# A change to a kernel

A Trainium2 kernel in raw Bass. Each change is traced through the code before it is run; then its result is given, and at the end why.

## The inputs

The reference program's inputs, by name, type and shape:

~~~text
x: float32 [4, 1024, 256]
ctx_1024: float32 [4, 64, 256]
mask_BxS2_bf0: bool [4, 64]
L0_attn_scaling: float32 [64]
L0_attn_qkv_w: float32 [1536, 256]
L0_attn_qkv_b: float32 [1536]
L0_attn_o_w: float32 [256, 1024]
L0_attn_o_b: float32 [256]
L0_xattn_Wq: float32 [256, 256]
L0_xattn_bq: float32 [256]
L0_xattn_Wkv: float32 [256, 512]
L0_xattn_bkv: float32 [512]
L0_xattn_Wout: float32 [256, 256]
L0_xattn_bout: float32 [256]
L0_ffn_signatures_raw: float32 [64, 256]
L0_ffn_knot_values: float32 [8]
L0_ffn_temperature: float32 [1]
L0_ffn_compress_w1: float32 [256, 64]
L0_ffn_compress_b1: float32 [64]
L0_ffn_compress_w2: float32 [64, 2]
L0_ffn_compress_b2: float32 [2]
L0_ffn_spline_w1: float32 [64, 2, 16]
L0_ffn_spline_b1: float32 [64, 16]
L0_ffn_spline_w2: float32 [64, 16, 1]
L0_ffn_spline_b2: float32 [64, 1]
L0_ffn_directions: float32 [64, 256]
L0_ffn_norm_gamma: float32 [256]
L0_ffn_norm_beta: float32 [256]
L0_ffn_output_scale: float32 [1]
~~~

## The kernel

This version passes the check below. Parts that the changes do not touch are left out, as marked.

~~~python
from contextlib import ExitStack
import concourse.bass as bass
import numpy as np
from concourse import mybir
F32 = mybir.dt.float32
F32R = mybir.dt.float32r
U8 = mybir.dt.uint8
ALU = mybir.AluOpType
ACT = mybir.ActivationFunctionType
AX = mybir.AxisListType
P = 128
B, SEQ, D = 4, 1024, 256
H, HD, KV = 16, 64, 4
CH = 512
NT = CH // P
# ... lines 16 to 21 left out
SC = 64
# ... lines 23 to 31 left out
EARLY_R, EARLY, LATE, ALONE = "early float32r", "early", "late", "alone"
COLUMNS = [("q_bias", PAIRS), ("k_bias", KV // 2), ("bq2", KC), ("bk2", KC), ("scaling", 1), ("cb1", 1)]
ROWS = [("v_bias", KV * HD), ("o_bias", D), ("bout2", D), ("gamma", D), ("beta", D), ("cb2", 2), ("knots", KNOTS),
        ("temperature", 1), ("out_scale", 1)]
ROWS_N = sum(n for _, n in ROWS)
INPUTS = [
    ("columns", (P, sum(n for _, n in COLUMNS))),
    ("rows", (1, sum(n for _, n in ROWS))),
    ("setup_rows", (1, D + HD)),
    ("x", (B * SEQ, D)),
    ("ctxT", (D, B * SC)),
    ("mask", (1, B * SC // 4)),
    ("qkv_wT", (D, (H + 2 * KV) * HD)),
    ("o_wT", (H * HD, D)),
    ("Wq", (D, D)),
    ("Wkv", (D, 2 * D)),
    ("Wout", (D, D)),
    ("sigT", (D, TILES)),
    ("cw1", (D, COMP)),
    ("cw2", (COMP, 2)),
    ("sw1", (TILES, 2 * GRID)),
    ("sb1", (TILES, GRID)),
    ("sw2", (TILES, GRID)),
    ("sb2", (TILES, 1)),
    ("directions", (TILES, D)),
    ("consts", (P, P + 16 + HB)),
# ... lines 58 to 64 stand in the diff
def chunk_of(job):
    return min(job, CHUNKS - 1)
def tiles_of(job):
    return NT if job < FIRST_HALF else NT // 2
def unit(u):
    t, p = divmod(u, PAIRS)
    return t, p, t // PER_BATCH, p // 2
NT_TIMES = "tiles"
SIGNALS = {
    "ones": {"ones": 1}, "minus_half": {"minus_half": 1}, "padding": {"padding": 6},
    "x_stats": {"bn_stats": NT, "moments": NT, "var_eps": 2, "rstd": 2}, "x_norm": {"normed": NT},
    "x_T": {"x_T": 1}, "x_split": {"xT_high": 1, "xT_low": 1},
    "scale_q": {"scaled": 1}, "split_q": {"weights_high": 1, "weights_low": 1}, "split_k": {"weights_high": 1, "weights_low": 1},
    "split_v": {"weights_high": 1, "weights_low": 1},
    "softplus": {"softplus": 16, "softplus_exp": 1, "softplus_ln": 1},
    "k_proj": {"k_proj": 1}, "k_split": {"k_full": 2}, "k_high": {"k_high": 1}, "k_low": {"k_low": 1},
    "v_proj": {"v_proj": 1}, "v_split": {"v_all": 1},
    "q_proj": {"q_proj": 1}, "q_split": {"q_high": 1, "q_low": 1},
    "max_d": {"max_d": 2, "relu": 1}, "max_s": {"max_s": 2, "row_max": 2},
    "max_rows": {"max_row": 32},
    "scores": {"key_scores": 2, "exp": 1}, "attend": {"attended": 2}, "raw_out": {"raw_out": 1},
    "add": {"prob_sum0": 1, "prob_sum1": 1},
    "sums": {"sums": 1}, "inv": {"ln_sum": 1, "inv_sum": 1}, "heads": {"heads_out": 1},
    "table_zero": {"table_zero": 1}, "bq2": {"bq2": 1}, "mask": {"mask_add": 2},
    "k2": {"k2": 1}, "k2T": {"k2T": 1}, "v2": {"v2": 1}, "v2_block": {"v2_block": 2},
    "sigs_a": {"sigs": 12}, "sigs_b": {"sigs": 3, "temp": 4},
    "out_proj": {"out_proj": 1}, "residual_bias": {"residual_bias": 1}, "x1": {"x1": 1, "bn_stats": 1},
    "stats": {"moments": NT_TIMES, "var_eps": 2, "rstd": 2}, "norm": {"normed": NT_TIMES},
    "norm_T": {"norm_T": 1}, "output_bias": {"output_bias": 1}, "norm_ev": {"normT": 1},
    "k2_block": {"k2_block": 2}, "q2": {"q2": 1}, "q2_ev": {"q2_done": 1},
    "scores2": {"scores2": 1}, "soft2": {"soft2": 3}, "exp2": {"exp2": 1}, "normal2": {"recip2": 2, "weights2": 1},
    "weights2T": {"weights2T": 1}, "p2T": {"p2T": 1}, "attended2": {"attended2": 1}, "out2": {"out2T": 1},
    "projected2": {"projected2": 1}, "x2": {"x2": 1, "bn_stats": 2},
    "route": {"route": 1}, "route_ev": {"route_done": 1}, "compress": {"compressed": 1}, "gelu": {"gelu": 1},
    "comp": {"comp": 1}, "tanh_a": {"tanh": 2}, "tanh_exp": {"tanh_exp": 1}, "tanh_b": {"tanh": 3},
    "cal_a": {"gate": 1}, "cal_exp": {"gate_exp": 1}, "cal_b": {"gate": 4}, "cal_d": {"gate": 1},
    "cal_e": {"knot": 4}, "cal_g": {"gate": 2}, "cal_h": {"knot": 2}, "first_max": {"pick": 5},
    "pick_tiles": {"picked": 1}, "tile_scores": {"tile_scores": 1}, "pick_one": {"picked": 1},
    "pickT": {"pickT": 1}, "pickT_ev": {"pickT_done": 1}, "gathered": {"gathered": 1},
    "gathered_ev": {"small": 1, "directions": 1}, "spline": {"spline": 4}, "mag": {"mag": 4},
    "y": {"y": 2, "bn_stats": 2}, "gamma": {"gamma": 1}, "beta": {"beta": 1}, "x3": {"x3": 1},
}
BANK_FREE = {
    "x_T": ("xT_low", "x_split", 0), "k_proj": ("k_full", "k_split", 0), "v_proj": ("v_all", "v_split", 0),
    "q_proj": ("q_low", "q_split", 0), "sums": ("ln_sum", "inv", 0),
    "k2": ("k2T", "k2T", 0), "v2": ("v2_block", "v2_block", 0), "out_proj": ("x1", "x1", 0),
    "norm_T": ("normT", "norm_ev", 0), "q2": ("q2_done", "q2_ev", 0), "scores2": ("soft2", "soft2", 0),
    "attended2": ("out2T", "out2", 0), "weights2T": ("p2T", "p2T", 0), "projected2": ("x2", "x2", 0),
    "route": ("route_done", "route_ev", 0), "compress": ("gelu", "gelu", 0), "comp": ("tanh", "tanh_a", 1),
    "pickT": ("pickT_done", "pickT_ev", 0), "gathered": ("directions", "gathered_ev", 0),
}
def signals_of(stage, key):
    if stage == "load":
        return {f"load_{key[0]}": 16}
    if stage == "load_x":
        return {"load_x_first" if key[0] == 1 else "load_x_in": 16}
    if stage == "k_diff":
        return {"k_diff": 3 if key[2] else 1}
    if stage == "k_swap":
        return {f"k_swap{key[1]}": 16 * 2}
    if stage == "max_swap":
        return {f"max_swap{key[1]}": 16 * 2}
    if stage in ("residual", "store"):
        return {f"{stage}{WORKSPACE[key[0]]}": 16}
    return {name: tiles_of(key[0]) if times == NT_TIMES else times for name, times in SIGNALS[stage].items()}
WORKSPACE = [""] * FIRST_HALF + ["_first", "_second"]
class Plan:
    def __init__(self):
        self.entries, self.seen = [], set()
        self.total, self.counts, self.so_far = {}, {}, {}
        self.rings = {"max": [0], "key": [3], "misc": [2, 6]}
        self.turn = {name: -1 for name in self.rings}
        self.holder, self.banks = {}, {}
    def put(self, stage, *key):
        entry = (stage, *key)
        assert entry not in self.seen, entry
        self.seen.add(entry)
        self.entries.append(entry)
        self.so_far[entry] = dict(self.total)
        for name, times in signals_of(stage, key).items():
            start = self.total.get(name, 0)
            self.total[name] = start + times
            self.counts[(name, *entry)] = (start, start + times)
    def take(self, ring, entry, n, freed):
        banks = self.rings[ring]
        self.turn[ring] = (self.turn[ring] + 1) % len(banks)
        at = banks[self.turn[ring]]
        self.banks[(entry, n)] = at, self.holder.get(at)
        self.holder[at] = freed
    def put_in_bank(self, stage, *key):
        signal, taker, behind = BANK_FREE[stage]
        self.put(stage, *key)
        self.take("misc", (stage, *key), 0, (signal, (taker, *key), behind))
def x_prep(plan, t):
# ... lines 159 to 163 left out
    yield EARLY
    for c in range(KC):
        plan.put_in_bank("x_T", t, c)
        yield LATE
        plan.put("x_split", t, c)
        if c < KC - 1:
            yield EARLY
    if t >= 2 and t % PER_BATCH == 0:
        plan.put("load_x", t + 1)
def k_projection(plan, b, half, c):
    plan.put_in_bank("k_proj", b, half, c)
    yield LATE
    plan.put("k_split", b, half, c)
    plan.put("k_diff", b, half, c)
    if c:
        plan.put("max_swap", b, half)
    yield LATE
    plan.put("k_high", b, half, c)
    yield LATE
    plan.put("k_low", b, half, c)
    plan.put("k_swap", b, half, c)
    if half and c and b < B - 1:
        plan.put("load_x", PER_BATCH * (b + 1))
def v_projection(plan, b, half, c):
    plan.put_in_bank("v_proj", b, half, c)
    yield LATE
    plan.put("v_split", b, half, c)
def q_projection(plan, u):
# ... lines 192 to 200 stand in the diff
    plan.put("inv", u)
    yield LATE
    plan.put("heads", u)
def setup(plan):
    yield LATE
    plan.put("bq2")
    plan.put("mask")
    yield EARLY
    for m in range(KC):
        plan.put_in_bank("k2", m)
        yield LATE
        plan.put("k2T", m)
        yield EARLY
    for b in range(B):
        plan.put_in_bank("v2", b)
        yield LATE
        plan.put("v2_block", b)
        yield EARLY if b < B - 1 else LATE
    plan.put("sigs_a")
    yield LATE
    plan.put("sigs_b")
def calibration(plan, j, which):
    plan.put("cal_a", j, which)
    yield EARLY
# ... lines 225 to 235 left out
def tail(plan, j):
    nt = tiles_of(j)
    plan.put("residual", j)
    yield EARLY
    for i in range(nt):
# ... lines 241 to 245 left out
        if i < nt - 1:
            yield EARLY
# ... lines 248 to 251 left out
    yield EARLY
# ... lines 253 to 259 left out
    yield EARLY
    if chunk_of(j) % PER_BATCH == 0:
        plan.put("k2_block", j)
    for m in range(KC):
# ... lines 264 to 266 left out
        yield EARLY
    count = KC * nt
    for n in range(count + 2):
# ... lines 270 to 280 left out
        if n < count:
            plan.put("soft2", j, n)
            yield EARLY
# ... lines 284 to 291 left out
        yield ALONE if n >= 2 and n % 2 == 0 and n < count else EARLY
    yield EARLY
    for pair in range(nt // 2):
# ... lines 295 to 297 left out
        yield EARLY if pair == 0 else LATE
# ... lines 299 to 302 left out
    yield EARLY
# ... lines 304 to 310 left out
    yield EARLY
# ... lines 312 to 316 left out
    yield EARLY
# ... lines 318 to 332 left out
    yield EARLY
# ... lines 334 to 336 left out
    yield EARLY
    for pair in range(nt // 2):
# ... lines 339 to 343 left out
        yield EARLY if pair < nt // 2 - 1 else LATE
# ... lines 345 to 357 left out
    plan.put("store", j)
class Lane:
    def __init__(self):
        self.work, self.wanted = [], {}
    def add(self, generator, phase=EARLY):
        self.work.append(generator)
        self.wanted[generator] = phase
    def go_on(self, at, phase):
        if at >= len(self.work) or self.wanted[self.work[at]] != phase:
# ... lines 367 to 369 left out
    def go_on_all(self, phase):
        return any([self.go_on(at, phase) for at in range(len(self.work))])
# ... lines 372 to 376 left out
def prologue(plan):
    for name in ("consts", "qkv_w", "columns", "setup_rows", "rows"):
        plan.put("load", name)
        if name == "consts":
            plan.put("load_x", 0)
            plan.put("load_x", 1)
# ... lines 383 to 406 left out
    for name in ("wkv", "ctxT", "mask", "sig", "wq2", "wout2", "cw1", "cw2", *TABLE_PARTS, "wo"):
        plan.put("load", name)
def work_at_steps():
    found = {}
    def at_step(step, lane, make, *args):
        found.setdefault(step, []).append((lane, make, args))
    period = PAIRS * KT
    for make, half, first in ((v_projection, 0, -3), (k_projection, 1, 2), (v_projection, 1, 6)):
        for c in range(PER_BATCH):
            at_step(first + c, "preps", make, 0, half, c)
    at_step(KT, "background", setup)
    for b in range(B - 1):
        start = b * PER_BATCH * period
        at_step(start + 2 * KT, "preps", x_prep, 2 * b + 2)
        at_step(start + 6 * KT, "preps", x_prep, 2 * b + 3)
        last = start + (PER_BATCH - 1) * period
        for half in range(2):
            for c in range(PER_BATCH):
                at_step(last + (4 * half + 4) * KT + 1 + 2 * c, "preps", k_projection, b + 1, half, c)
                at_step(last + (4 * half + 5) * KT + 2 + 2 * c, "preps", v_projection, b + 1, half, c)
    for t in range(CHUNKS - 1):
        at_step((t + 1) * period + FINISH_BEHIND + 1, "background", tail, t)
    return found
def attention(plan):
    units, preps, background = Lane(), Lane(), Lane()
    lanes = {"preps": preps, "background": background}
    extra = work_at_steps()
    for step in range(-Q_AHEAD, UNITS * KT + FINISH_BEHIND + 2):
# ... lines 435 to 441 stand in the diff
                units.add(make(plan, u), phase)
        for lane, make, args in extra.get(step, []):
            lanes[lane].add(make(plan, *args), EARLY_R if make in (k_projection, v_projection) else EARLY)
        crowded = units.go_on_all(EARLY_R)
        prepared = preps.go_on(0, EARLY_R)
        crowded = units.go_on_all(EARLY) or crowded
        prepared = prepared or preps.go_on(0, EARLY)
        if not prepared and not background.go_on(0, EARLY) and not crowded:
            background.go_on(0, ALONE)
        u, kt = unit_at(-PV_BEHIND)
        if u is not None:
            plan.put("attend", u, kt)
            if kt == KT - 1:
                plan.put("raw_out", u)
            if kt:
                plan.put("add", u, kt)
        units.go_on_all(LATE)
        preps.go_on(0, LATE)
        background.go_on(0, LATE)
        u, kt = unit_at(0)
        if u is not None:
            plan.put("scores", u, kt)
            plan.take("key", ("scores", u, kt), 0, ("exp", ("scores", u, kt), 0))
        u, i = unit_at(MAX_AHEAD)
        if u is not None:
# ... lines 467 to 472 stand in the diff
        for generator in lane.work:
            run(generator)
def last_tail(plan):
    plan.holder[4], plan.holder[1] = plan.holder[3], plan.holder[0]
    plan.holder[7] = "prob_sum0", ("add", UNITS - 1, KT - 1), 0
    plan.rings["misc"] = [2, 6, 7, 3, 4, 0, 1]
    halves = [tail(plan, FIRST_HALF), tail(plan, SECOND_HALF)]
    for _ in range(HALF_AHEAD):
        next(halves[0])
    while halves:
        halves = [half for half in halves if next(half, None) is not None]
class Workspace:
    def __init__(self, nt, first, allocate):
        self.nt, self.first = nt, first
        cols = nt * P
        def new(name, *shape):
            return allocate(name, [P, *shape])
        self.a = new("buf_a", nt, D)
        self.b = new("buf_b", nt, D)
        self.c = new("buf_c", KC, cols)
        self.d = new("buf_d", KC * cols)
        self.weights = [new(f"weights{i}", HB * SC) for i in range(2)]
        self.row_stat = new("row_stat", 3, HB)
        self.p2T = new("p2T", 4, 2 * P)
# ... lines 497 to 505 left out
        self.picked_by = flat[:, 2 * words:3 * words].rearrange("p (i c t) -> p i c t", i=nt, c=CL)
        self.hidden = flat[:, 3 * words:3 * words + 2 * nt * GRID].rearrange("p (a i n) -> p a i n", a=2, i=nt)
        self.steps_by = flat[:, 3 * words:4 * words].rearrange("p (n k) -> p n k", k=KNOTS)
        self.mag = new("mag", nt)
        self.stats = new("stats", nt, 6)
        self.moments = new("moments", nt, 2)
        self.rstd = new("rstd", 4, nt)
        self.directions = self.d[:, :].rearrange("p (i d) -> p i d", i=nt)
class Waits:
    def __init__(self, engine):
        self.engine, self.passed = engine, {}
    def wait_ge(self, semaphore, value):
        if value > self.passed.get(semaphore.name, 0):
            self.passed[semaphore.name] = value
            self.engine.wait_ge(semaphore, value)
def build(nc, ins, out):
    plan = Plan()
    prologue(plan)
    attention(plan)
    last_tail(plan)
    with ExitStack() as ctx:
        S = {name: ctx.enter_context(nc.semaphore(name)) for name in plan.total}
        def sb(name, shape, dtype=F32):
            return ctx.enter_context(nc.sbuf_tensor(name, shape, dtype))
        def psum(name):
            return ctx.enter_context(nc.psum_tensor(name, [P, 512], F32))
        def after(signal, stage, *key):
            assert stage in ("load", "load_x", "residual", "store", "k_diff", "k_swap", "max_swap") or signal in SIGNALS[stage], (signal, stage)
            return S[signal], plan.counts.get((signal, stage, *key), (0, 0))[1]
        def before(signal, stage, *key):
            return plan.counts[(signal, stage, *key)][0]
        def ahead_of(signal, stage, *key):
            return S[signal], plan.so_far[(stage, *key)].get(signal, 0)
        def loaded(name):
            return after(f"load_{name}", "load", name)
        names = ["misc0", "attended", "misc1", "running_sum"]
        max_scores = ctx.enter_context(nc.psum_tensor("max_scores", [P, 2, 512], F32))
        key_scores = ctx.enter_context(nc.psum_tensor("key_scores", [P, 2, 512], F32))
        banks = [max_scores[:, 0, :], max_scores[:, 1, :]] + [psum(name) for name in names]
        banks[3:3] = [key_scores[:, 0, :], key_scores[:, 1, :]]
        attended, running_sum = banks[5], banks[7]
        def bank(stage, *key, n=0):
            return banks[plan.banks[((stage, *key), n)][0]]
        def freed(stage, *key, n=0):
            held = plan.banks[((stage, *key), n)][1]
            if held is None:
                return S["ones"], 0
            signal, (taker, *its_key), behind = held
            semaphore, value = after(signal, taker, *its_key)
            return semaphore, value - behind
        consts = sb("consts_sb", [P, P + 16 + HB])
        ident = consts[:, 0:P]
        knot_row = consts[:, P:P + 8]
        rank_row = consts[:, P + 8:P + 16]
        head_block = consts[:, P + 16:P + 16 + HB]
        ones = sb("ones", [P, HD])
# ... lines 562 to 569 left out
        minus_half = sb("minus_half", [P, NT])
        wq_hl = sb("wq_hl", [P, 2, KC, H * HD], F32R)
        wk_hl = sb("wk_hl", [P, 2, KC, KV * HD], F32R)
        wv_hl = sb("wv_hl", [P, 2, KC, KV * HD], F32R)
        wo = sb("wo", [P, PAIRS, D])
        x_in = sb("x_in", [P, NT, D])
# ... lines 576 to 578 left out
        v_all = sb("v_all", [P, KT, KV * HD])
        q_high = [sb(f"q_high{i}", [P, CH], F32R) for i in range(3)]
        q_low = [sb(f"q_low{i}", [P, CH], F32R) for i in range(3)]
        shift_row = [sb(f"shift_row{i}", [P, CH], F32R) for i in range(2)]
        shift_ones = sb("shift_ones", [P, P], F32R)
        row_max = [sb(f"row_max{i}", [P, 2, NT]) for i in range(2)]
# ... lines 585 to 588 left out
        raw_out = sb("raw_out", [P, CH])
# ... lines 590 to 602 left out
        main = Workspace(NT, 0, sb)
# ... lines 604 to 619 left out
        halves = [Workspace(NT // 2, first, carve) for first in (0, NT // 2)]
        spaces = [main] * FIRST_HALF + halves
        staged = heads_out[:, :, :].rearrange("p a b -> p (a b)")[:, 0:KC * (H + 2 * KV) * HD]
        staged = staged.rearrange("p (c n) -> p c n", c=KC)
        setup_rows = main.b[:, 2:4, :].rearrange("p a b -> p (a b)")[:, 0:D + HD]
# ... lines 625 to 627 left out
        mask_words = main.b[:, 3, HD:2 * HD].bitcast(mybir.dt.uint32)
        mask_u8 = main.b[:, 3, HD:2 * HD].bitcast(U8)
# ... lines 630 to 633 left out
        def k_diff(c):
            return x_words[:, (1 - c) * CH:(2 - c) * CH]
        def rows_and_place(head, g):
            return slice(head * HD, (head + 1) * HD), 0 if g % 2 == head else 1
# ... lines 638 to 641 left out
        def x_loaded(t):
            return after("load_x_first" if t == 1 else "load_x_in", "load_x", t)
        def prob_slot(u, kt, head):
            return probs[(u * KT + kt) % len(probs)][:, head, :]
# ... lines 646 to 660 left out
        def _(sync):
            sp = Waits(sync)
            sources = {
# ... lines 664 to 666 left out
                "setup_rows": (setup_rows, ins["setup_rows"].broadcast_to([P, D + HD])),
                "rows": (rows_sb[:, :], ins["rows"].broadcast_to([P, ROWS_N])),
# ... lines 669 to 680 left out
            def load(name):
                if name == "wkv":
                    sp.wait_ge(*after("x_T", "x_T", 1, KC - 1))
                if name in ("mask", "sig"):
                    sp.wait_ge(*after("softplus", "softplus"))
                if name in TABLE_PARTS:
                    sp.wait_ge(*after("table_zero", "table_zero"))
                sync.dma_start(*sources[name]).then_inc(S[f"load_{name}"], 16)
            def load_x(t):
                rows = ins["x"][t * CH:(t + 1) * CH, :].rearrange("(i p) d -> p i d", p=P)
                if t >= 2 and t % PER_BATCH == 0:
                    sp.wait_ge(*after("k_low", "k_low", t // PER_BATCH - 1, 1, 1))
                elif t >= 2:
                    sp.wait_ge(*after("x_T", "x_T", t - 1, KC - 1))
                sync.dma_start(x_of(t)[:, :, :], rows).then_inc(S["load_x_first" if t == 1 else "load_x_in"], 16)
            def residual(j):
                rows = ins["x"][rows_of(j), :].rearrange("(i p) d -> p i d", p=P)
                if j == 0:
                    sp.wait_ge(*after("v2", "v2", B - 1))
                elif j < FIRST_HALF:
                    sp.wait_ge(*after("x3", "x3", j - 1, NT // 2 - 1))
                else:
                    sp.wait_ge(*after("sums", "sums", UNITS - 1))
                    sp.wait_ge(*after("store", "store", FIRST_HALF - 1))
                sync.dma_start(spaces[j].a[:, :, :], rows).then_inc(S[f"residual{WORKSPACE[j]}"], 16)
            def store(j):
                sp.wait_ge(*after("x3", "x3", j, tiles_of(j) // 2 - 1))
                rows = out[rows_of(j), :].rearrange("(i p) d -> p i d", p=P)
                sync.dma_start(rows, spaces[j].b[:, :, :]).then_inc(S[f"store{WORKSPACE[j]}"], 16)
            def swap(buffer, *at, signal):
                for here, there in ((0, HD), (HD, 0)):
                    sync.dma_start(buffer[(slice(there, there + HD), 1, *at)].bitcast(F32),
                                   buffer[(slice(here, here + HD), 0, *at)].bitcast(F32)).then_inc(S[signal], 16)
            def max_swap(b, half):
                sp.wait_ge(S["k_diff"], before("k_diff", "k_diff", b, half, 1) + 1)
                sp.wait_ge(*after("k_full", "k_split", b, half, 1))
                sp.wait_ge(*after("key_scores", "scores", last_unit(b, half), KT - 1))
                swap(k_max, half, slice(0, SEQ), signal=f"max_swap{half}")
            def k_swap(b, half, c):
                sp.wait_ge(*after("k_low", "k_low", b, half, c))
# ... lines 721 to 733 stand in the diff
                    stages[stage](*key)
            for j in (FIRST_HALF - 1, FIRST_HALF, SECOND_HALF):
                sp.wait_ge(*after(f"store{WORKSPACE[j]}", "store", j))
        @block.tensor
        def _(tensor):
            pe = Waits(tensor)
            def three_products(ps_out, lhs, rhs):
                terms = [(a, b, c) for c in range(KC) for a, b in ((0, 0), (0, 1), (1, 0))]
                for n, (a, b, c) in enumerate(terms):
                    done = tensor.matmul(ps_out, lhs(a, c), rhs(b, c), start=n == 0, stop=n == len(terms) - 1)
                return done
            def transposes(ps, src, nt, c):
                for i in range(nt):
                    done = tensor.transpose(ps[:, i * P:(i + 1) * P], src[:, i, c * P:(c + 1) * P], ident)
                return done
            def x_T(t, c):
                pe.wait_ge(*after("normed", "x_norm", t))
                pe.wait_ge(*freed("x_T", t, c))
                pe.wait_ge(*loaded("consts"))
                transposes(bank("x_T", t, c), x_of(t), NT, c).then_inc(S["x_T"])
            def k_proj(b, half, c):
                t = b * PER_BATCH + c
                buf = xT[t % 3]
                pe.wait_ge(*freed("k_proj", b, half, c))
# ... lines 758 to 761 left out
            def v_proj(b, half, c):
                t = b * PER_BATCH + c
                buf, ps, n = xT[t % 3], bank("v_proj", b, half, c), KV // 2 * HD
# ... lines 765 to 767 left out
                for i in range(NT):
# ... lines 769 to 780 left out
            def max_pair(u, i, first, signal):
                _, _, b, g = unit(u)
                pe.wait_ge(*after("q_high", "q_split", u))
                pe.wait_ge(*after(f"max_swap{g // 2}", "max_swap", b, g // 2))
                for head in range(2):
                    rows, place = rows_and_place(head, g)
                    tensor.matmul(max_scores[:, head, :], q_high[u % 3][rows, i * P:(i + 1) * P],
                                  k_max[rows, place, g // 2, first:first + 512], start=True, stop=True).then_inc(S[signal])
            def max_d(u, i):
                pe.wait_ge(*freed("max_d", u, i))
                max_pair(u, i, 0, "max_d")
            def max_s(u, i):
                pe.wait_ge(*freed("max_s", u, i))
                max_pair(u, i, 512, "max_s")
            def scores(u, kt):
                _, _, b, g = unit(u)
                half, keys = g // 2, slice(kt * P, (kt + 1) * P)
                high, low = q_high[u % 3], q_low[u % 3]
                pe.wait_ge(*freed("scores", u, kt))
                pe.wait_ge(*after("q_low", "q_split", u))
                pe.wait_ge(*after(f"k_swap{half}", "k_swap", b, half, 1))
                for part, q in ((0, high), (0, low), (1, high)):
                    for head in range(2):
                        rows, place = rows_and_place(head, g)
                        last = part == 1 and kt
                        done = tensor.matmul(key_scores[:, head, :], k_chain[rows, place, part, half, keys], q[rows, :],
                                             start=kt == 0 and part == 0 and q is high, stop=bool(last), skip_group_check=True)
# ... lines 808 to 818 stand in the diff
                for head in range(2):
                    pe.wait_ge(*after("exp", "scores", u, kt))
                    pe.wait_ge(*after("v_all", "v_split", b, g // 2, 0))
                    pe.wait_ge(*after("v_all", "v_split", b, g // 2, 1))
                    if kt == 0:
                        pe.wait_ge(*after("raw_out", "raw_out", u - 1))
                    tensor.matmul(attended[head * HD:(head + 1) * HD, :], v_all[:, kt, g * HD:(g + 1) * HD],
                                  prob_slot(u, kt, head), start=kt == 0,
                                  stop=kt == KT - 1).then_inc(S["attended"])
            def sums(u):
                ps = bank("sums", u)
                pe.wait_ge(*freed("sums", u))
                pe.wait_ge(*after("ones", "ones"))
                for head in range(2):
                    pe.wait_ge(*after(f"prob_sum{head}", "add", u, KT - 1))
                    done = tensor.matmul(ps[head * HD:(head + 1) * HD, :], ones[:, :], prob_sum[head][:, :],
                                         start=True, stop=True)
                done.then_inc(S["sums"])
            def k2(m):
                ps = bank("k2", m)
                pe.wait_ge(*freed("k2", m))
                pe.wait_ge(*loaded("wkv"))
                pe.wait_ge(*loaded("ctxT"))
                for c in range(KC):
# ... lines 843 to 853 left out
            def out_proj(j, i):
                t, ps = chunk_of(j), bank("out_proj", j, i)
                rows = slice((spaces[j].first + i) * P, (spaces[j].first + i + 1) * P)
                pe.wait_ge(*freed("out_proj", j, i))
                pe.wait_ge(*loaded("wo"))
                for p in range(PAIRS):
                    pe.wait_ge(*after("heads_out", "heads", t * PAIRS + p))
                    done = tensor.matmul(ps[:, 0:D], heads_out[:, p, rows], wo[:, p, :],
# ... lines 862 to 955 left out
            stages = {
                "x_T": x_T, "k_proj": k_proj, "v_proj": v_proj, "q_proj": q_proj, "max_d": max_d,
                "max_s": max_s,
                "scores": scores, "attend": attend, "sums": sums, "k2": k2, "v2": v2, "out_proj": out_proj,
# ... lines 960 to 967 left out
        def _(scalar):
# ... lines 969 to 971 left out
            def soft(k):
                return main.c[:, :, :].rearrange("p a b -> p (a b)")[:, k * (HD + 1):(k + 1) * (HD + 1)]
# ... lines 974 to 980 left out
            def norm(j, k):
                act.wait_ge(*after("rstd", "stats", j, k))
                if k == 1 and j:
                    act.wait_ge(*after("store", "store", min(j, FIRST_HALF) - 1))
# ... lines 985 to 1001 left out
            def k_split(b, half, c):
# ... lines 1003 to 1005 left out
                if c == 0:
# ... lines 1007 to 1010 left out
                    scalar.activation(k_diff(c)[:, 0:P], ps[:, 0:P], ACT.Identity, bias=bias).then_inc(S["k_full"])
                else:
                    act.wait_ge(*after("k_low", "k_low", b, half, 0))
                    scalar.activation(k_full(c), ps[:, :], ACT.Identity, bias=bias).then_inc(S["k_full"])
                    act.wait_ge(*after("key_scores", "scores", last_unit(b, half), KT - 1))
                    scalar.activation(k_max[:, 0, half, 512:SEQ], ps[:, :], ACT.Identity, bias=bias).then_inc(S["k_full"])
            def k_high(b, half, c):
                act.wait_ge(*after("k_full", "k_split", b, half, c))
                act.wait_ge(*after("k_diff", "k_diff", b, half, c))
                act.wait_ge(*after("key_scores", "scores", last_unit(b, half), KT - 1))
                scalar.activation(k_chain[:, 0, 0, half, c * CH:(c + 1) * CH], k_diff(c), ACT.Copy).then_inc(S["k_high"])
            def q_split(u):
# ... lines 1023 to 1025 left out
                act.wait_ge(*after("key_scores", "scores", u - 3, KT - 1))
                scalar.activation(q_high[u % 3][:, :], bank("q_proj", u)[:, :], ACT.Identity,
                                  bias=q_bias[:, p:p + 1]).then_inc(S["q_high"])
            def max_d(u, i):
                act.wait_ge(*after("max_d", "max_d", u, i))
                if i:
                    act.wait_ge(*after("row_max", "max_s", u, i - 1))
                else:
                    act.wait_ge(*after("row_max", "max_s", u - 1, NT - 1))
                scalar.activation(relu[:, :, :], max_scores[:, :, :], ACT.Relu).then_inc(S["relu"])
            def scores(u, kt):
                last_u, last_kt = prob_before(u, kt)
                act.wait_ge(*after("key_scores", "scores", u, kt))
                if last_u >= 0:
                    act.wait_ge(*after("attended", "attend", last_u, last_kt))
                    for head in range(2):
                        act.wait_ge(*after(f"prob_sum{head}", "add", last_u, max(last_kt, 1)))
                scalar.activation(probs[(u * KT + kt) % len(probs)][:, :, :], key_scores[:, :, :],
                                  ACT.Exp).then_inc(S["exp"])
            def raw_out_(u):
                act.wait_ge(*after("attended", "attend", u, KT - 1))
                act.wait_ge(*after("heads_out", "heads", u - 1))
                scalar.activation(raw_out[:, :], attended[:, :], ACT.Copy).then_inc(S["raw_out"])
# ... lines 1049 to 1070 left out
            def q2_ev(j, m):
# ... lines 1072 to 1074 left out
                if 1 <= j < FIRST_HALF:
                    act.wait_ge(*after("y", "y", j - 1, NT // 2 - 1))
# ... lines 1077 to 1082 left out
            def p2T(j, n):
# ... lines 1084 to 1087 left out
                elif 1 <= j < FIRST_HALF:
                    act.wait_ge(*after("gathered", "gathered", j - 1, NT - 1))
# ... lines 1090 to 1134 left out
            stages = {
                "x_norm": x_norm, "norm": norm, "x_split": x_split, "softplus": softplus, "k_split": k_split, "k_high": k_high, "q_split": q_split,
                "max_d": max_d, "scores": scores, "raw_out": raw_out_, "inv": inv, "k2T": k2T_, "norm_ev": norm_ev, "q2_ev": q2_ev,
# ... lines 1138 to 1145 left out
        def _(vector):
            dve = Waits(vector)
            def soft(k):
                return main.c[:, :, :].rearrange("p a b -> p (a b)")[:, k * (HD + 1):(k + 1) * (HD + 1)]
# ... lines 1150 to 1158 left out
            def x_stats(t):
                dve.wait_ge(*x_loaded(t))
                dve.wait_ge(*ahead_of("moments", "x_stats", t))
                bn_stats(main, x_of(t), range(NT))
# ... lines 1163 to 1176 left out
            def q_columns(part):
                return slice(0, 2 * P) if part == 0 else slice(2 * P, H * HD)
            def split_k():
                split_weights(wk_hl, H * HD, "split_k")
            def scale_q(part):
                columns = q_columns(part)
                wq = staged[:, :, columns].rearrange("p c (h d) -> p c h d", d=HD)
                dve.wait_ge(*loaded("qkv_w"))
                dve.wait_ge(*after("softplus", "softplus"))
                vector.tensor_tensor(wq, wq, soft(1)[:, 0:HD].unsqueeze(1).unsqueeze(1).broadcast_to([P, KC, wq.shape[2], HD]),
# ... lines 1187 to 1191 left out
            def split_v():
                split_weights(wv_hl, (H + KV) * HD, "split_v")
            def softplus():
# ... lines 1195 to 1197 left out
                vector.tensor_copy(scaling[:, 0:HD], main.b[:, 3, 0:HD]).then_inc(S["softplus"])
                dve.wait_ge(*loaded("columns"))
                vector.tensor_copy(scaling[:, HD:HD + 1], scaling_column).then_inc(S["softplus"])
# ... lines 1201 to 1222 left out
                vector.tensor_tensor(minus, minus, least, ALU.add).then_inc(S["softplus"])
                dve.wait_ge(S["softplus"], n + 13)
                vector.scalar_tensor_tensor(out=least, in0=scaling, scalar=0.0, in1=minus,
                                            op0=ALU.max, op1=ALU.add).then_inc(S["softplus"])
                dve.wait_ge(S["softplus"], n + 14)
                vector.tensor_scalar(minus, least, R_SOFTPLUS_0 / HD ** 0.5, None, ALU.mult).then_inc(S["softplus"])
                dve.wait_ge(S["softplus"], n + 15)
                vector.tensor_scalar(q_bias[:, :], q_bias[:, :], minus[:, HD:HD + 1], None, ALU.mult).then_inc(S["softplus"])
            def v_split(b, half, c):
                n = KV // 2 * HD
                dve.wait_ge(*after("v_proj", "v_proj", b, half, c))
                dve.wait_ge(*loaded("rows"))
                dve.wait_ge(*after("attended", "attend", (b * PER_BATCH - 1) * PAIRS + 4 * half + 3, KT - 1))
                vector.tensor_tensor(
                    v_all[:, c * NT:(c + 1) * NT, half * n:(half + 1) * n],
                    bank("v_proj", b, half, c)[:, :].rearrange("p (i n) -> p i n", i=NT),
                    v_bias[:, half * n:(half + 1) * n].unsqueeze(1).broadcast_to([P, NT, n]),
                    ALU.add).then_inc(S["v_all"])
            def q_split(u):
                _, p, _, _ = unit(u)
                dve.wait_ge(*after("q_high", "q_split", u))
                vector.scalar_tensor_tensor(
                    out=q_low[u % 3][:, :], in0=bank("q_proj", u)[:, :], scalar=q_bias[:, p:p + 1],
                    in1=q_high[u % 3][:, :].bitcast(F32), op0=ALU.add, op1=ALU.subtract).then_inc(S["q_low"])
# ... lines 1247 to 1253 stand in the diff
                        out=relu[:, head, :], in0=max_scores[:, head, :], in1=relu[:, head, :], scale=1.0, scalar=-3.4e38,
                        op0=ALU.add, op1=ALU.max,
                        accum_out=row_max[u % 2][:, head, i:i + 1]).then_inc(S["row_max"])
            def add(u, kt):
                probabilities = prob_slot(u, kt, 0)
                dve.wait_ge(*after("exp", "scores", u, kt))
                so_far = running_sum[:, :] if kt > 1 else prob_slot(u, 0, 0)
                total = running_sum[:, :] if kt < KT - 1 else prob_sum[0][:, :]
                if kt == 1:
                    dve.wait_ge(*after("prob_sum0", "add", u - 1, KT - 1))
                else:
                    dve.wait_ge(*after("prob_sum0", "add", u, kt - 1))
                if kt == KT - 1:
                    dve.wait_ge(*after("sums", "sums", u - 1))
                vector.tensor_tensor(total, so_far, probabilities, ALU.add).then_inc(S["prob_sum0"])
            def bq2_():
                dve.wait_ge(*loaded("columns"))
                vector.tensor_scalar(bq2[:, :], bq2[:, :], XHD ** -0.5, None, ALU.mult).then_inc(S["bq2"])
            def mask():
                n = before("mask_add", "mask")
                dve.wait_ge(*loaded("mask"))
                vector.tensor_copy(mask_add[:, :], mask_u8).then_inc(S["mask_add"])
                dve.wait_ge(S["mask_add"], n + 1)
                vector.tensor_scalar(mask_add[:, :], mask_add[:, :], -3e38, 3.0, ALU.mult, ALU.mult).then_inc(S["mask_add"])
            def v2_block_(b):
# ... lines 1279 to 1282 left out
                for hh in range(2):
                    rows = slice(hh * SC, (hh + 1) * SC)
                    vector.tensor_tensor(
                        v2_block[rows, b, :, hh, :], ps[rows, 0:D].rearrange("p (j a n) -> p j a n", a=2, n=XHD)[:, :, hh, :],
                        bv2[rows, :].rearrange("p (j a n) -> p j a n", a=2, n=XHD)[:, :, hh, :],
# ... lines 1288 to 1308 left out
            def sigs_b():
# ... lines 1310 to 1316 left out
                dve.wait_ge(*loaded("rows"))
# ... lines 1318 to 1336 left out
            def soft2(j, n):
# ... lines 1338 to 1351 left out
                elif 1 <= j < FIRST_HALF:
                    dve.wait_ge(*after("weights2T", "weights2T", j - 1, KC * NT - 2 + n))
# ... lines 1354 to 1372 left out
            def tanh_a(j):
                nt, comp, base = tiles_of(j), spaces[j].comp, before("tanh", "tanh_a", j)
                dve.wait_ge(*after("comp", "comp", j))
                dve.wait_ge(*loaded("rows"))
# ... lines 1377 to 1463 left out
            stages = {
                "ones": ones_, "x_stats": x_stats, "x_split": x_split, "split_k": split_k,
                "split_q": split_q, "split_v": split_v, "softplus": softplus, "scale_q": scale_q, "v_split": v_split,
                "q_split": q_split, "max_s": max_s, "add": add, "bq2": bq2_, "mask": mask,
# ... lines 1468 to 1476 left out
        def _(gpsimd):
# ... lines 1478 to 1480 left out
            def padding():
                zeroed = [shift_row[0][:, :].bitcast(F32), shift_row[1][:, :].bitcast(F32),
                          shift_ones[:, :].bitcast(F32), v2_block[:, :, :, :, :]]
# ... lines 1484 to 1486 left out
                for n, row in enumerate((0, HD)):
                    pool.wait_ge(S["padding"], len(zeroed) + n)
                    gpsimd.memset(shift_ones[row:row + 1, :].bitcast(F32), -1.0).then_inc(S["padding"])
# ... lines 1490 to 1509 left out
            def k_diff_(b, half, c):
                base, keys, last = before("k_diff", "k_diff", b, half, c), k_full(c), CH - P
                pool.wait_ge(*after("k_full", "k_split", b, half, c))
                if c == 0:
                    gpsimd.tensor_tensor(k_diff(c)[:, P:CH], keys[:, P:CH], keys[:, 0:last], ALU.subtract).then_inc(S["k_diff"])
                else:
                    pool.wait_ge(*after("key_scores", "scores", last_unit(b, half), KT - 1))
                    gpsimd.tensor_tensor(k_max[:, 0, half, 0:512], k_full(0), keys, ALU.subtract).then_inc(S["k_diff"])
                    pool.wait_ge(S["k_diff"], base + 1)
                    gpsimd.tensor_tensor(k_diff(c)[:, 0:P], keys[:, 0:P], k_full(0)[:, last:CH], ALU.subtract).then_inc(S["k_diff"])
                    pool.wait_ge(S["k_diff"], base + 2)
                    gpsimd.tensor_tensor(k_diff(c)[:, P:CH], keys[:, P:CH], keys[:, 0:last], ALU.subtract).then_inc(S["k_diff"])
            def k_low(b, half, c):
                cols = slice(c * CH, (c + 1) * CH)
                pool.wait_ge(*after("k_high", "k_high", b, half, c))
                gpsimd.tensor_tensor(k_chain[:, 0, 1, half, cols], k_diff(c), k_chain[:, 0, 0, half, cols].bitcast(F32),
                                     ALU.subtract).then_inc(S["k_low"])
            def add(u, kt):
                probabilities = prob_slot(u, kt, 1)
                pool.wait_ge(*after("exp", "scores", u, kt))
# ... lines 1530 to 1537 left out
            def heads(u):
                t, p, _, _ = unit(u)
                pool.wait_ge(*after("raw_out", "raw_out", u))
                pool.wait_ge(*after("inv_sum", "inv", u))
                pool.wait_ge(*after("out_proj", "out_proj", t - 1, NT - 1))
                pool.wait_ge(*after("weights_low", "split_v"))
                gpsimd.tensor_tensor(heads_out[:, p, :], raw_out[:, :], inv_sum[:, :], ALU.mult).then_inc(S["heads_out"])
# ... lines 1545 to 1548 left out
            def residual_bias(j, pair):
                pool.wait_ge(*after(f"residual{WORKSPACE[j]}", "residual", j))
                pool.wait_ge(*loaded("rows"))
# ... lines 1552 to 1555 left out
            def k2_block_(j):
                b = chunk_of(j) // PER_BATCH
                pool.wait_ge(*after("k2T", "k2T", KC - 1))
                pool.wait_ge(*after("attended2", "attended2", j - 1, KC * NT - 2))
# ... lines 1560 to 1622 left out
            stages = {
                "minus_half": (minus_half_, "minus_half"), "padding": (padding, "padding"),
                "table_zero": (table_zero, "table_zero"), "x_stats": (x_stats, "rstd"), "stats": (stats, "rstd"),
                "k_diff": (k_diff_, "k_diff"), "k_low": (k_low, "k_low"), "add": (add, "prob_sum1"), "heads": (heads, "heads_out"),
# ... lines 1627 to 1632 left out
            for stage, *key in plan.entries:
                if stage in stages:
                    pool.wait_ge(*previous)
                    make, signal = stages[stage]
                    make(*key)
                    previous = after(signal, stage, *key)
def kernel(**inputs):
# ... lines 1640 to 1649 left out
    arrays = {
# ... lines 1651 to 1653 left out
        "columns": np.concatenate([
            qkv_b[0:H * HD].reshape(PAIRS, P).T, qkv_b[H * HD:(H + KV) * HD].reshape(KV // 2, P).T,
            a["L0_xattn_bq"].reshape(KC, P).T, a["L0_xattn_bkv"][0:D].reshape(KC, P).T,
            np.tile(a["L0_attn_scaling"], 2).reshape(P, 1), np.tile(a["L0_ffn_compress_b1"], 2).reshape(P, 1)], axis=1),
        "rows": np.concatenate([
            qkv_b[(H + KV) * HD:], a["L0_attn_o_b"], a["L0_xattn_bout"], a["L0_ffn_norm_gamma"],
            a["L0_ffn_norm_beta"], a["L0_ffn_compress_b2"], a["L0_ffn_knot_values"], a["L0_ffn_temperature"],
            a["L0_ffn_output_scale"]]).reshape(1, ROWS_N),
        "setup_rows": np.concatenate([a["L0_xattn_bkv"][D:], a["L0_attn_scaling"]]).reshape(1, D + HD),
# ... lines 1663 to 1679 left out
    for name, shape in INPUTS:
        array = np.ascontiguousarray(arrays[name])
        assert array.shape == shape, (name, array.shape)
        in_map[f"in_{name}"] = array
        ins[name] = nc.dram_tensor(f"in_{name}", shape, mybir.dt.from_np(array.dtype), kind="ExternalInput").ap()
# ... lines 1685 to 1688 left out
~~~

## The check

Each version is built for the chip and then run in the instruction-level simulator with its race detector on. The run must end, and the outputs must be finite and agree with the reference within bounds. A version can fail by a data race, a semaphore race, a deadlock, NaN or inf, wrong values, a read of memory that it has not written, or a refusal by the build. The simulator fills memory that was never written with NaN and refuses most reads of bytes that still belong to an earlier tile.

## Change 1, to the kernel above

~~~diff
--- before.py
+++ after.py
@@ -58,7 +58,7 @@
 ]
 TABLE_PARTS = {"sw1": (0, 2 * GRID), "sb1": (2 * GRID, GRID), "sw2": (3 * GRID, GRID), "sb2": (4 * GRID, 1),
                "directions": (SMALL, D)}
-Q_AHEAD, MAX_AHEAD, SHIFT_AHEAD, PV_BEHIND, FINISH_BEHIND = 14, 11, 4, 2, 4
+Q_AHEAD, MAX_AHEAD, PV_BEHIND, FINISH_BEHIND = 14, 11, 2, 4
 HALF_AHEAD = 5
 FIRST_HALF, SECOND_HALF = CHUNKS - 1, CHUNKS
 JOBS = CHUNKS + 1
@@ -192,9 +192,6 @@
     plan.put_in_bank("q_proj", u)
     yield LATE
     plan.put("q_split", u)
-def shift(plan, u):
-    plan.put("max_rows", u)
-    yield
 def finish(plan, u):
     plan.put_in_bank("sums", u)
     yield LATE
@@ -435,7 +432,7 @@
         def unit_at(offset):
             u, r = divmod(step + offset, KT)
             return (u, r) if 0 <= u < UNITS else (None, r)
-        for offset, make, phase in ((Q_AHEAD, q_projection, EARLY_R), (SHIFT_AHEAD, shift, EARLY),
+        for offset, make, phase in ((Q_AHEAD, q_projection, EARLY_R),
                                     (-(KT - 1) - FINISH_BEHIND, finish, EARLY)):
             u, r = unit_at(offset)
             if u is not None and r == 0:
@@ -467,6 +464,8 @@
             stage, taken = (("max_d", "relu"), ("max_s", "row_max"))[i % 2]
             plan.put(stage, u, i // 2)
             plan.take("max", (stage, u, i // 2), 0, (taken, (stage, u, i // 2), 0))
+            if i % 2:
+                plan.put("max_rows", u, i // 2)
         for lane in (units, preps, background):
             lane.tidy()
     for lane in (preps, background):
@@ -721,13 +720,13 @@
                 sp.wait_ge(*after("k_high", "k_high", b, half, c))
                 sp.wait_ge(*after("key_scores", "scores", last_unit(b, half), KT - 1))
                 swap(k_chain, slice(0, 2), half, slice(c * CH, (c + 1) * CH), signal=f"k_swap{half}")
-            def max_rows(u):
-                sp.wait_ge(*after("row_max", "max_s", u, NT - 1))
+            def max_rows(u, i):
+                sp.wait_ge(*after("row_max", "max_s", u, i))
                 sp.wait_ge(*after("key_scores", "scores", u - 2, 0))
                 sp.wait_ge(*after("padding", "padding"))
                 for head in range(2):
-                    row = shift_row[u % 2][head * HD:head * HD + 1, :].bitcast(F32)
-                    sync.dma_start(row, row_max[u % 2][:, head, :]).then_inc(S["max_row"], 16)
+                    row = shift_row[u % 2][head * HD:head * HD + 1, i * P:(i + 1) * P].bitcast(F32)
+                    sync.dma_start(row, row_max[u % 2][:, head, i:i + 1]).then_inc(S["max_row"], 16)
             stages = {"load": load, "load_x": load_x, "k_swap": k_swap, "max_rows": max_rows, "max_swap": max_swap, "residual": residual, "store": store}
             for stage, *key in plan.entries:
                 if stage in stages:
@@ -808,11 +807,11 @@
                         if last:
                             done.then_inc(S["key_scores"])
                 if kt == 0:
-                    pe.wait_ge(*after("max_row", "max_rows", u))
+                    pe.wait_ge(*after("max_row", "max_rows", u, NT - 1))
                     pe.wait_ge(*after("padding", "padding"))
                     for head in range(2):
                         rows = slice(head * HD, (head + 1) * HD)
-                        tensor.matmul(key_scores[:, head, :], shift_ones[rows, :], shift_row[u % 2][rows, :].rearrange("k (p i) -> k i p", i=NT),
+                        tensor.matmul(key_scores[:, head, :], shift_ones[rows, :], shift_row[u % 2][rows, :],
                                       start=False, stop=True, skip_group_check=True).then_inc(S["key_scores"])
             def attend(u, kt):
                 _, _, b, g = unit(u)
@@ -1247,7 +1246,7 @@
             def max_s(u, i):
                 done = before("max_s", "max_s", u, i)
                 dve.wait_ge(*after("relu", "max_d", u, i))
-                dve.wait_ge(*after("max_row", "max_rows", u - 2))
+                dve.wait_ge(*after("max_row", "max_rows", u - 2, NT - 1))
                 for head in range(2):
                     dve.wait_ge(S["max_s"], done + head + 1)
                     vector.tensor_tensor_reduce(
~~~

### Trace

1. Hunks in order.
- Constants: `SHIFT_AHEAD` is removed; `MAX_AHEAD` stays 11.
- Plan: the `shift` generator goes.
- Attention loop: its tuple entry goes. After each `max_s` put (odd `i`) comes `plan.put("max_rows", u, i // 2)`. This is one entry per query tile, four per unit instead of one.
- SP: `max_rows(u, i)` moves one column of `row_max[u % 2]` per head into 128 columns of `shift_row[u % 2]`, incrementing `max_row`.
- PE: the wait in `scores` at kt 0 takes key `(u, NT - 1)`, and the moving operand is `shift_row` without the rearrange.
- DVE: the wait in `max_s` takes key `(u - 2, NT - 1)`.

2. Layout. Before, the DMA wrote p-major, so position p*4+i held `row_max[p, head, i]`, and the view `"k (p i) -> k i p"` put query i*128+p in order. Now trip i writes positions i*128 to i*128+127 with p running. Trip 0 fills 0–127, trip 2 fills 256–383 and trip 3 fills 384–511. The plain slice therefore reads query i*128+p, which matches `q_high[u % 3][rows, i * P:(i + 1) * P]` in `max_pair`. The order of values is right.

3. Operands. Each DMA now moves 128 elements: destination [1,128], source [128,1], 4 bytes per partition. The source takes partitions through dim 0 and the destination is one row, so the Trainium skill's rule on partitions for SBUF-side DMA patterns is kept. The element counts agree. The new moving operand has 64 rows by 512 fp32 columns and one bank of output, which is legal. Unwritten rows other than 0 and 64 are zeroed by `padding`, on which both SP and PE wait.

4. Counts. `SIGNALS` gives `max_row` 32 per entry, and `max_rows` issues two DMAs of 16, so each entry adds exactly 32. Unit u now covers 128u to 128u+128. Entry (0,0) runs 0→32, (0,3) 96→128, (5,3) 736→768 and (6,0) 768→800. `after("max_row", "max_rows", u, NT - 1)` gives 128(u+1). For negative units the lookup returns 0. The totals are consistent.

5. Could SP now block in a cycle? `max_rows(u, i)` waits for `row_max` of `max_s(u, i)`, put just before it, and for `key_scores` of `scores(u - 2, 0)`, put at step 8(u-2). Entry (u,0) is put at step 8u-10, later than 8u-16. Its waits all point to earlier plan entries. The first entry, (0,0), at step -10, follows the prologue loads in the SP order; the padding put is in lines left out, and the wait for it existed before. No cycle appears in the printed lines.

6. Reuse of buffers. `max_rows(u, 0)` overwrites columns of `shift_row[u % 2]` last read by `scores(u-2, 0)`. At kt 0 the two increments of `key_scores` come from the shift matmuls themselves (`last` is 0 for kt 0), so the wait covers that read. Writes to `row_max[u % 2]` by unit u column i while SP reads column i-1 are on different bytes. Against unit u-2, DVE waits for 128(u-1). These hold if the semaphore values mean what the waits take them to mean, which the next step tests.

7. Can a later unit's DMA fill the count that PE waits for? Placement by the loop: `max_s(u, i)` is at step 8u-11+2i+1.
- (u,3) falls on step 8u-4.
- (u+1,0) falls on step 8(u+1)-10 = 8u-2.
- `scores(u, 0)` falls on step 8u.

For u=5, entry (5,3) is at step 36, entry (6,0) at 38, and PE's wait for 768 at step 40. The DMAs of (6,0) are therefore issued ahead of that wait in the plan.

What holds (6,0) back? Its lines are `sp.wait_ge(*after("row_max", "max_s", u, i))`, which needs `max_s(6, 0)`; `after("key_scores", "scores", u - 2, 0)`, which is `scores(4, 0)` at step 32; and padding. None of these requires the `max_row` DMAs of (5,3) to have landed.

8. Could the chain behind `max_s(6, 0)` imply it indirectly? DVE's `max_s(6, 0)` waits for `after("max_row", "max_rows", u - 2, NT - 1)`, which is unit 4's total, 640. PE's matmuls for it wait for `q_high`, `max_swap` and the freed bank, whose releases are `relu` and `row_max`. Earlier on PE, the last kt 0 wait was in `scores(4, 0)`, again 640. ACT's `max_d` waits for `row_max` of the preceding tile. Nothing reaches 768, and SP itself never waits on `max_row`. So the two DMAs of (5,3) and the two of (6,0) can be in flight together on one semaphore.

9. Does queue order on SP save it? The Trainium skill's DMA page states that completion is not FIFO per issuing engine. It also states that two in-flight DMAs sharing a semaphore let a wait for the earlier one's total pass on the later one's increments. Here, 736 + 32 from (6,0) makes 768 with the whole of (5,3) absent. PE would then read columns 384–511 of `shift_row[1]` while (5,3) may still write them.

The first trip shows the same. Unit 0 waits for 128, and (1,0) at step -2 waits only on `row_max` of `max_s(1, 0)`, since `scores(-1, 0)` resolves to 0. Its increments precede step 0. For the last unit, 63, no later unit exists and the wait is sound.

10. Was the old form open to this? Old `max_rows(u+1)` waited for `max_s(u+1, 3)`, at step 8u+4. PE issues that tile's matmuls after `scores(u, 0)`, which had already passed the wait on unit u's total. One unit's two DMAs were thus always consumed before the next unit's were issued. The change breaks exactly that order. Within one unit, sharing the semaphore among eight DMAs is harmless, as the wait is for the full sum.

11. DVE's wait for 128(u-1) in `max_s(u, 0)` has the same weakness: (u-1, 0) to (u-1, 3) can be issued before it. It is met after PE's wait in the usual order and adds no earlier fault.

12. Weighing. Layout, counts, shapes and plan order close. The open fault is the `max_row` wait in `scores` at kt 0, which increments of the next unit's first tile can satisfy in place of the current unit's last tile. It is structural, present from unit 0 on, though not shown for every unit. A possible overlapping read of `shift_row` follows from the same missing order. In typical timing the values would probably be right, so a detector of semaphore ordering should be what reports it. The forecast is a semaphore race on `max_row`; a pass is left only if the detector treats one queue's DMAs as completing in order.

Verdict before the run: it fails with a semaphore race (chance of passing: 17 in 100).

### Result

The version failed with a semaphore race.

~~~text
SemaphoreRace: PE (I-1197) waits for semaphore $153 max_row >= 128, which can be met by SP (I-90) (incremented it to 16), SP (I-91) (incremented it to 32), SP (I-93) (incremented it to 48), SP (I-94) (incremented it to 64), SP (I-96) (incremented it to 80), SP (I-97) (incremented it to 96), SP (I-99) (incremented it to 112), SP (I-100) (incremented it to 128) and also by SP (I-91) (incremented it to 32), SP (I-93) (incremented it to 48), SP (I-94) (incremented it to 64), SP (I-96) (incremented it to 80), SP (I-97) (incremented it to 96), SP (I-99) (incremented it to 112), SP (I-100) (incremented it to 128), SP (I-102) (incremented it to 144): on hardware the wait may pass after either.
~~~

## Trying a fix

Steps 7 and 9 found it: PE's `max_row >= 128` counts I-90 to I-100 of unit 0, and I-102, reaching 144, belongs to entry (1,0). SP needs the preceding unit's full count before issuing; that also covers the DVE wait of step 11.

~~~diff
--- before.py
+++ after.py
@@ -723,4 +723,5 @@
             def max_rows(u, i):
                 sp.wait_ge(*after("row_max", "max_s", u, i))
+                sp.wait_ge(*after("max_row", "max_rows", u - 1, NT - 1))
                 sp.wait_ge(*after("key_scores", "scores", u - 2, 0))
                 sp.wait_ge(*after("padding", "padding"))
~~~

Every DMA of unit u is now issued after all eight increments of unit u-1 have arrived. An increment that a PE or DVE wait did not count is thus ordered after those it counted. For unit 0 the value is 0, and no count changes. The new wait needs only DMAs already issued, so it adds no cycle. The remaining risk is a second fault, in left-out lines, that the first one hid. Chance of passing: 88 in 100.

The patched version passed the check.

The run confirms that with SP's wait on `max_row` the check reports no race; the patched version was not run on a chip. The patch cures the fault, for DVE's wait as well as PE's. It keeps one entry per query tile, but gives up the overlap of one unit's `max_rows` DMAs with the next unit's, and SP's later entries queue behind that wait.

## Why change 1 failed

The deciding rule is on the Trainium skill's DMA page: two DMAs in flight on one semaphore can let a wait pass early, and completion is not FIFO per issuing engine. A chip would therefore be exposed: PE could read `shift_row[0]` before a column block has landed. Whether the output would come out wrong there was not tried. Before the change, step 10's order on PE kept the next unit's increments behind the wait.

The trace in hindsight. The forecast was right. Steps 7 to 9 decided it, and step 9's "(1,0) at step -2" is the reported pair of units. Its worked case drops both DMAs of (5,3); the message drops only one DMA of unit 0, by the same arithmetic.

Step 3 is false in "512 fp32 columns": `shift_row` is declared `[P, CH], F32R`. Nothing followed from it. The numbers 736 + 32 = 768, 640 for unit 4, and steps 8u-4, 8u-2 and 8u hold on recount.

Steps 3 and 5 lean partly on left-out lines, for the zeroing and for the `padding` entry.

The failing result settles PE's wait. Step 11's DVE wait was not reported. The patched version lacks that weakness too, since SP issues unit u-1 only once the total of unit u-2 has arrived.

To carry over. When a change splits one DMA group into pieces issued earlier on a shared semaphore, check for each wait whether the next group's first piece can be issued before that wait passes. If it can, those of its increments that the wait does not count have to be ordered after those that the wait counts, for instance by a wait of the issuing engine for the preceding group's total, or go to another semaphore.
